# A change to a kernel

A Trainium2 kernel in raw Bass. Each change is traced through the code before it is run; then its result is given, and at the end why.

## The inputs

From the reference program:

~~~python
kernel_name = 'mk_gnn_ffn_d2_gnn_r8_39edf8'
~~~

The reference program's inputs, by name, type and shape:

~~~text
x: float32 [6250, 256]
src: int32 [106250]
dst: int32 [106250]
edge_attr3_1x1: float32 [106250, 1, 1]
L0_gnn_W: float32 [256, 256]
L0_gnn_w_att_src: float32 [1, 4, 64]
L0_gnn_w_att_dst: float32 [1, 4, 64]
L0_ffn_gamma: float32 [256]
L0_ffn_beta: float32 [256]
L0_ffn_Wr: float32 [256, 8]
L0_ffn_br: float32 [8]
L0_ffn_W1: float32 [8, 256, 512]
L0_ffn_b1: float32 [8, 512]
L0_ffn_W2: float32 [8, 512, 256]
L0_ffn_b2: float32 [8, 256]
L1_gnn_W: float32 [256, 256]
L1_gnn_attn_l: float32 [8, 32]
L1_gnn_attn_r: float32 [8, 32]
L1_ffn_Wr: float32 [256, 8]
L1_ffn_br: float32 [8]
L1_ffn_W1: float32 [8, 256, 512]
L1_ffn_b1: float32 [8, 512]
L1_ffn_W2: float32 [8, 512, 256]
L1_ffn_b2: float32 [8, 256]
L1_ffn_gamma: float32 [256]
L1_ffn_beta: float32 [256]
~~~

## The kernel

This version passes the check below. Parts that the changes do not touch are left out, as marked.

~~~python
import concourse.bass as bass
from concourse import mybir
import math
from contextlib import ExitStack, contextmanager
F32 = mybir.dt.float32
BF16 = mybir.dt.bfloat16
F32R = mybir.dt.float32r
I32 = mybir.dt.int32
U32 = mybir.dt.uint32
ALU = mybir.AluOpType
ACT = mybir.ActivationFunctionType
AX = mybir.AxisListType
ENGINE = mybir.EngineType
N = 6250
D = 256
NE = 106250
P = 128
KD = D // P
# ... lines 19 to 22 left out
TB = 125
NB = -(-N // P)
# ... lines 25 to 27 left out
PADN = N + P
NSLOT = 4
AHEAD = 3
G = 104
GT = TILES // G
GTOK = 2 * TB
NG = N // GTOK
E = 8
HID = 512
KH = HID // P
# ... lines 38 to 41 left out
GROUP = 4
# ... lines 43 to 50 left out
ROWS_OF_TILE = 256
SUB = ROWS_OF_TILE // P
NT = (2 * N + E * (ROWS_OF_TILE - 1)) // ROWS_OF_TILE
MOST = -(-N // ROWS_OF_TILE)
REGION = (MOST + 1) * ROWS_OF_TILE
PASSES = ((0, 0), (0, 1), (1, 0))
HEADS = (4, 8)
SBUF_END = 229344
AT_NODES = 24704
AT_W1 = AT_NODES + 20480
AT_W2 = AT_W1 + 4 * E * KD * HID
AT_XP = AT_W2 + 4 * E * KH * D
# ... lines 63 to 81 left out
class Kernel:
# ... lines 83 to 86 left out
    def sem(self, name):
        if name not in self.sems:
            self.sems[name] = self.nc.alloc_semaphore(name=name)
        return self.sems[name]
    def sb(self, name, shape, dt=F32):
        return self.stack.enter_context(self.nc.sbuf_tensor(name, shape, dt))
    def at(self, name, offset, shape, dt=F32):
        return self.nc.alloc_sbuf_tensor_at(name, shape, dt, offset=self.arena + offset)
# ... lines 95 to 102 left out
    def phase(self):
        outer = self.stack
        with ExitStack() as self.stack:
            yield
        self.stack = outer
def emit(nc, a):
# ... lines 109 to 114 stand in the diff
        k.iota_b = k.sb("iota_b", [P, P], BF16)
        k.part = k.sb("part", [P, 1])
        k.ones = k.sb("ones", [P, 1])
        k.eps = k.sb("eps", [P, 1])
        k.seg = k.dram("seg_start_penalty", [TILES, P])
        k.segr = k.dram("seg_end_penalty", [TILES, P])
        k.reld = k.dram("rel_rows", [TILES, P], BF16)
# ... lines 122 to 130 left out
        k.yab = k.dram("yab", [1 + 2 * N + ROWS_OF_TILE, D])
# ... lines 132 to 140 left out
        with k.phase():
            k.arena = -(-(SBUF_END - k.nc.sbuf_bytes_remaining) // 32) * 32
            k.srcE = k.sb("srcE1", [P, TILES], I32)
            k.relE = k.sb("relE1", [P, TILES])
            k.n0 = k.sb("n0_1", [1, TILES], I32)
            k.single_row = k.sb("single_row1", [1, TILES])
            k.first_row = k.sb("first_row1", [1, TILES])
            with k.phase():
# ... lines 149 to 154 stand in the diff
                k.zero = k.sb("zero", [P, 1])
                k.blank = k.sb("blank", [P, SUB, D + 1])
                k.expert = k.sb("f0expert", [1, NT], I32)
                k.tile_row = k.sb("f0tile_row", [1, NT], I32)
                k.stage(middle)
# ... lines 160 to 165 left out
def view(words, at, *dims):
    names = "abcde"[:len(dims)]
    part = words[:, at:at + math.prod(dims)]
    return part.rearrange(f"p ({' '.join(names)}) -> p {' '.join(names)}", **dict(zip(names, dims)))
def rows_of(ap, row):
    return ap[bass.ds(row, ROWS), :].rearrange("(b p) d -> p b d", p=TB)
def row_groups(count, size=None):
    size = size or GROUP
    whole, tail = divmod(count, P)
    groups = [(i * P, min(size, whole - i), 0) for i in range(0, whole, size)]
# ... lines 176 to 183 left out
def begin(k):
    nc, a, H = k.nc, k.a, HEADS[0]
    x = a["x"]
    W = D + 2 * H
    S = lambda name: k.sem(f"begin_{name}")
# ... lines 189 to 193 left out
    k.edst = k.dram("edst0", [PADN, 3 * H], BF16)
    with k.phase():
# ... lines 196 to 219 left out
        psT = [k.ps[:, u, 0:KD * P].rearrange("p (h n) -> p h n", h=KD) for u in range(3)]
        psO = [k.ps[:, 3 + u, 0:W] for u in range(3)]
        psW = k.ps[:, 6, 0:512].rearrange("p (h n) -> p h n", h=KD)
        psA = k.ps[:, 7, 0:KD * 2 * H].rearrange("p (h n) -> p h n", h=KD)
        view = lambda ap: ap.rearrange("(g p) e -> p g e", p=G)
        loads = [(dT[:, :, :], view(a["dst_t"])), (prevT[:, :, :], view(a["dst_prev_t"])),
                 (nextT[:, :, :], view(a["dst_next_t"])), (dE[:, :], a["dst_e"]),
# ... lines 227 to 230 left out
        with nc.Block() as block:
            @block.sync
            def _(sp):
# ... lines 234 to 262 left out
                for g in range(NGRP):
# ... lines 264 to 267 left out
                    if g == NGRP - 5:
                        sp.wait_ge(S("step"), PREP)
                        sp.dma_start(view(k.seg), pen[:, :, :]).then_inc(S("kept"), 16)
                        sp.dma_start(view(k.segr), penr[:, :, :]).then_inc(S("kept"), 16)
                        sp.dma_start(view(k.reld), relT[:, :, :]).then_inc(S("kept"), 16)
# ... lines 273 to 286 left out
            def _(dve):
# ... lines 288 to 296 left out
                    dve.sem_inc(S("pause"), 1)
# ... lines 298 to 301 left out
                    dve.sem_inc(S("pause"), 1)
# ... lines 303 to 310 left out
                def rows(g):
                    u = g % XRING
                    dve.wait_ge(S("rstd"), g + 1)
                    dve.sem_inc(S("pause"), 1)
                    for b, n in blocks(g):
                        nc.vector.tensor_scalar(xb[0:n, u, b, :], xb[0:n, u, b, :], mv[0:n, u, b, 0:1], mv[0:n, u, b, 1:2],
                                                ALU.subtract, ALU.mult).then_inc(S("normed"), 1)
# ... lines 318 to 356 left out
            def _(pe):
# ... lines 358 to 368 left out
                def size(m):
# ... lines 370 to 378 left out
                    pe.sem_inc(S("pause"), 1)
# ... lines 380 to 387 left out
                    pe.sem_inc(S("pause"), 1)
# ... lines 389 to 398 left out
            def _(pool):
                nc.gpsimd.memset(k.acc[:, :, :], 0.0).then_inc(S("cleared"), 1)
                pool.wait_ge(S("zpad"), 1)
                pool.dma_start(k.edst[N:PADN, :], zpad[:, :]).then_inc(S("pad"), 16)
                for g, (row, full, tail) in enumerate(groups):
# ... lines 404 to 409 left out
                    pool.sem_inc(S("pause"), 1)
                    nc.gpsimd.tensor_copy(parts[0:n, u, 0:count, 0, :], value).then_inc(S("part0"), 1)
                    pool.wait_ge(S("part0"), g + 1)
                    nc.gpsimd.tensor_tensor(rest[0:n, u, 0:count, 0, :], value, parts[0:n, u, 0:count, 0, :], ALU.subtract).then_inc(S("rest0"), 1)
# ... lines 414 to 416 left out
                    nc.gpsimd.tensor_tensor(rest[0:n, u, 0:count, 1, :], rest[0:n, u, 0:count, 0, :], parts[0:n, u, 0:count, 1, :], ALU.subtract).then_inc(S("rest1"), 1)
# ... lines 418 to 420 left out
                pool.wait_ge(S("cleared"), 1)
            @block.scalar
            def _(act):
# ... lines 424 to 429 left out
                def size(m):
# ... lines 431 to 433 left out
                def turned(m):
# ... lines 435 to 438 left out
                    nc.scalar.copy(xt[:, m % 3, :, 0:n], psT[m % 3][:, :, 0:n]).then_inc(S("xt"), 1)
                def product(m):
# ... lines 441 to 445 left out
                    nc.scalar.copy(tb[0:n, u, b, :], psO[m % 3][0:n, :]).then_inc(S("row"), 1)
# ... lines 447 to 456 left out
def norm_stats(k, dve, tag, x, stats, mv, out, n):
    for b in range(x.shape[1]):
        last = k.nc.vector.bn_stats(stats[:, b, :], x[:, b, :])
    last.then_inc(k.sem(tag + "_stats"), 1)
def norm_var(k, dve, tag, x, stats, mv, out, n):
    dve.wait_ge(k.sem(tag + "_stats"), n)
    dve.sem_inc(k.sem(tag + "_pause"), 1)
    for b in range(x.shape[1]):
        last = k.nc.vector.bn_aggr(mv[:, b, :], stats[:, b, :])
    last.then_inc(k.sem(tag + "_var"), 1)
def norm_root(k, dve, tag, x, stats, mv, out, n):
    dve.wait_ge(k.sem(tag + "_root"), n)
    dve.sem_inc(k.sem(tag + "_pause"), 1)
    k.nc.vector.reciprocal(mv[:, :, 1:2], mv[:, :, 1:2]).then_inc(k.sem(tag + "_rstd"), 1)
def norm_rows(k, dve, tag, x, stats, mv, out, n, each=None, between=None):
    dve.wait_ge(k.sem(tag + "_rstd"), n)
    for b in range(x.shape[1]):
        last = k.nc.vector.tensor_scalar(out[:, b, :], x[:, b, :], mv[:, b, 0:1], mv[:, b, 1:2], ALU.subtract, ALU.mult)
# ... lines 475 to 484 left out
def root_step(k, tag, act, mv, n):
    act.wait_ge(k.sem(tag + "_var"), n)
    k.nc.scalar.activation(mv[:, :, 1:2], mv[:, :, 1:2], ACT.Sqrt, bias=k.eps[0:TB, :]).then_inc(k.sem(tag + "_root"), 1)
def table1(k):
    nc, a, H = k.nc, k.a, HEADS[1]
    W = D + 2 * H
    S = lambda name: k.sem(f"tab_{name}")
# ... lines 492 to 520 left out
    def rows_of_group(ap, g, at=0):
# ... lines 522 to 535 left out
    def first_x(sp):
        sp.wait_ge(k.sem("ex_up"), 2 * NT)
        for g in range(XRING):
            load_x(sp, g)
    def sync(sp):
# ... lines 541 to 553 left out
        sp.wait_ge(k.sem("ex_w1p"), NT)
# ... lines 555 to 570 left out
    def vector(dve):
        nc.vector.memset(zpad[:, :], 0.0).then_inc(S("zpad"), 1)
        def sums(g):
            u = g % XRING
            dve.wait_ge(S(f"x{u}"), 48 * (g // XRING + 1))
            dve.sem_inc(S("pause"), 1)
            for j in range(2):
# ... lines 578 to 580 left out
                last.then_inc(S("half" if j == 0 else "sum"), 1)
                dve.wait_ge(S("half" if j == 0 else "sum"), g + 1)
                dve.sem_inc(S("pause"), 1)
# ... lines 584 to 589 left out
            dve.sem_inc(S("pause"), 1)
# ... lines 591 to 593 left out
        def rows(g):
# ... lines 595 to 600 left out
            dve.sem_inc(S("pause"), 1)
            for b in range(count):
                nc.vector.tensor_scalar(xn[0:n, g % TRING, b, :], xb[0:n, u, b, :], mv[0:n, u, b, 0:1], mv[0:n, u, b, 1:2],
                                        ALU.subtract, ALU.mult).then_inc(S("normed"), 1)
# ... lines 605 to 620 left out
    def tensor(pe):
        pe.wait_ge(S("w"), 32)
        pe.wait_ge(k.sem("ex_evicted"), NT)
# ... lines 624 to 639 left out
            pe.sem_inc(S("pause"), 1)
# ... lines 641 to 649 left out
            pe.sem_inc(S("pause"), 1)
# ... lines 651 to 659 left out
    def gpsimd(pool):
        pool.wait_ge(S("zpad"), 1)
        pool.dma_start(k.edst[N:PADN, :], zpad[:, :]).then_inc(S("pad"), 16)
        for g in range(NGRP):
# ... lines 664 to 668 left out
            pool.sem_inc(S("pause"), 1)
            nc.gpsimd.tensor_copy(parts[0:n, u, 0:count, 0, :], value).then_inc(S("part0"), 1)
            pool.wait_ge(S("part0"), g + 1)
            nc.gpsimd.tensor_tensor(rest[0:n, u, 0:count, 0, :], value, parts[0:n, u, 0:count, 0, :], ALU.subtract).then_inc(S("rest0"), 1)
# ... lines 673 to 675 left out
            nc.gpsimd.tensor_tensor(rest[0:n, u, 0:count, 1, :], rest[0:n, u, 0:count, 0, :], parts[0:n, u, 0:count, 1, :], ALU.subtract).then_inc(S("rest1"), 1)
# ... lines 677 to 679 left out
    def scalar(act):
# ... lines 681 to 684 left out
        def turned(m):
# ... lines 686 to 690 left out
            nc.scalar.copy(xt[:, m % 3, :, 0:n], psT[m % 3][:, :, 0:n]).then_inc(S("xt"), 1)
        def product(m):
            g, b = block_of[m]
            n, u = sizes[g][b], g % TRING
            act.wait_ge(S("product"), m + 1)
            if b == 0 and g >= TRING:
                act.wait_ge(S(f"stored{u}"), 32 * (g // TRING))
            nc.scalar.copy(tb[0:n, u, b, :], psO[m % 3][0:n, :]).then_inc(S("row"), 1)
# ... lines 699 to 705 stand in the diff
            if b == 0 and g + 2 < NGRP:
                root(g + 2)
            turned(m)
            clear(m)
            if m:
# ... lines 711 to 713 left out
def edges(k, layer):
    nc, a, H = k.nc, k.a, HEADS[layer]
# ... lines 716 to 719 left out
    S = lambda name: k.sem(f"edge{layer}_{name}")
    with k.phase():
# ... lines 722 to 749 left out
        ps = k.ps
        psX, psR, psA, psF = ps[0:R, 4, 0:P], ps[:, 5, 0:R], ps[:, 6, 0:R], ps[:, 7, 0:3]
        psCol, psCol2 = ps[0:R, 4, 256:257], ps[0:R, 4, 258:259]
        psFwd, psBack = ps[0:1, 5, P:P + FLAT], ps[0:1, 5, 320:320 + FLAT]
        flat = lambda ap: ap.rearrange("o (h j) -> o h j", h=H)
        hj = lambda ap: ap.rearrange("p (h j) -> p h j", h=H)
        aggr = [ps[:, q, 0:3 * P].rearrange("p (s n) -> p s n", s=3) for q in range(NSLOT)]
        with nc.Block() as block:
            @block.gpsimd
            def _(pool):
                for c in range(CHUNKS):
# ... lines 761 to 764 left out
                    for j in range(CH):
                        row = k.srcE[:, c * CH + j:c * CH + j + 1].bitcast(U32)
                        nc.gpsimd.indirect_dma_start(
                            g[:, u, j, :], None, k.rows, bass.IndirectOffsetOnAxis(ap=row, axis=0),
# ... lines 769 to 772 left out
            def _(sp):
                def load(c, i, u, used=True):
                    _, at0 = nc.values_load_multi_w_load_instructions(
                        k.n0[0:1, bass.ds(c * CH, CH)], engines=[ENGINE.SP], min_val=0, max_val=N - 1,
                        skip_runtime_bounds_check_because="destinations are nodes, clamped at zero on the chip")
# ... lines 778 to 781 left out
                    sem = S(f"loaded{u}")
                    sp.dma_start(relrow[:, u, :].rearrange("p (o n) -> p o n", o=1),
                                 k.reld[bass.ds(rows, CH), :].rearrange("(o t) e -> o (t e)", o=1).rearrange("(z o) n -> z o n", z=1).to_broadcast([P, 1, CH * P])).then_inc(sem, 16)
                    for h in range(H):
                        sp.dma_start(pen[h * CH:(h + 1) * CH, u, :], k.seg[bass.ds(rows, CH), :]).then_inc(sem, 16)
                        sp.dma_start(penr[h * CH:(h + 1) * CH, u, :], k.segr[bass.ds(rows, CH), :]).then_inc(sem, 16)
                    for j in range(CH):
                        sp.dma_start(edw[:, u, j, :], k.edst[bass.ds(at0[j], P), :]).then_inc(sem, 16)
# ... lines 790 to 794 left out
            def act_scores(act, c, i, u):
                n = c + 1
                def first():
                    gathered(act, c, i, u)
                    act.wait_ge(S("zz0"), n)
                    nc.scalar.copy(hj(esrc[:, :]), g[:, u, :, D:W].rearrange("p j h -> p h j")).then_inc(S("esrc"), 1)
                def small():
                    nc.scalar.copy(relc[:, u, :], k.relE[:, bass.ds(c * CH, CH)]).then_inc(S("relc"), 1)
                    nc.scalar.copy(flat(cpen[:, 0:FLAT])[:, :, 1:CH + 1],
                                   k.single_row[0:1, bass.ds(c * CH, CH)].rearrange("o (z j) -> o z j", z=1).to_broadcast([1, H, CH])).then_inc(S("cpen"), 1)
                def expand():
                    act.wait_ge(S("expanded"), n * 4 + 4)
                    act.wait_ge(S("ce"), n * CE - (CE - 1))
                    nc.scalar.copy(hj(ad[:, :]), psA.rearrange("p (j h) -> p h j", h=H)).then_inc(S("ad"), 1)
                def exps():
                    act.wait_ge(S("diff"), n + 1)
                    nc.scalar.activation(wt[:, u, :], dd[:, :], ACT.Exp).then_inc(S("exp"), 1)
                def factor():
# ... lines 813 to 815 left out
                    nc.scalar.activation(frow[:, D:D + H], ce[:, 1, :], ACT.Exp).then_inc(S("frow"), 1)
# ... lines 817 to 821 left out
                    pe.sem_inc(S("pause"), 1)
# ... lines 823 to 856 left out
            def dve_scores(dve, c, i, u):
                n = c + 1
                scan = nc.vector.tensor_tensor_scan
                def one_hot():
                    loaded(dve, i, u)
                    dve.wait_ge(S("expanded"), n * 4)
                    dve.sem_inc(S("pause"), 1)
                    nc.vector.tensor_scalar(pt[:, :], relrow[:, u, :], k.part[:, :], None, ALU.is_equal).then_inc(S("pt"), 1)
# ... lines 865 to 905 left out
                def diff():
# ... lines 907 to 909 left out
                    nc.vector.tensor_tensor(dd[:, :], ll[:, 0, :], ll[:, 1, :], ALU.subtract).then_inc(S("diff"), 1)
# ... lines 911 to 946 left out
            def message_of(dve, c, u, j):
                nc.vector.tensor_tensor(msg[:, j % NSLOT, :].rearrange("p (h d) -> p h d", h=H), g[:, u, j, 0:D].rearrange("p (h d) -> p h d", h=H),
                                        weight(u, j).to_broadcast([P, H, DH]), ALU.mult).then_inc(S("msg_dve"), 1)
# ... lines 950 to 1013 left out
            def _(dve):
                for q in range(NSLOT):
                    nc.vector.memset(ps[:, q, :], 0.0).then_inc(S("added"), 1)
# ... lines 1017 to 1060 left out
def dispatch(k):
    nc, a, H = k.nc, k.a, HEADS[0]
    DH = D // H
    S = lambda name: k.sem(f"n0_{name}")
# ... lines 1065 to 1089 left out
    before = k.sb("n0before", [P, P], BF16)
# ... lines 1091 to 1102 left out
    ps = k.ps
    psX = [ps[:, q, 0:D + H] for q in range(4)]
    psY = [ps[:, 4 + q, 0:KD * P].rearrange("p (h n) -> p h n", h=KD) for q in range(2)]
# ... lines 1106 to 1113 left out
    def sync(sp):
# ... lines 1115 to 1131 left out
        for g in range(NGRP):
# ... lines 1133 to 1137 left out
            if 3 <= g < 3 + E:
                e = g - 3
                sp.dma_start(k.w1[:, e, :, :], a["L0_ffn_W1"][e].rearrange("(h p) n -> p h n", p=P)).then_inc(S("w"), 16)
                sp.dma_start(k.w2[:, e, :, :], a["L0_ffn_W2"][e].rearrange("(c p) n -> p c n", p=P)).then_inc(S("w"), 16)
# ... lines 1142 to 1151 left out
    def tensor(pe):
        def turn_in(g, b):
# ... lines 1154 to 1159 left out
            nc.tensor.transpose(psX[m % 4][0:n, D:D + H], k.acc[0:H, KD, row:row + n], k.ident[0:H, 0:H]).then_inc(S("turned_in"), 1)
# ... lines 1161 to 1165 left out
            pe.sem_inc(S("pause"), 1)
# ... lines 1167 to 1174 left out
            pe.sem_inc(S("pause"), 1)
# ... lines 1176 to 1198 left out
    def scalar(act):
# ... lines 1200 to 1208 left out
        def rows_again(g, b):
            uy, n, m, nb = g % Y0RING, sizes[g][b], first_block[g] + b, len(sizes[g])
            act.wait_ge(S("y"), m + 1)
            if b == 0:
                nc.scalar.copy(y[0:n, uy, 0:nb, :, D], dest[0:n, m:m + nb, :]).then_inc(S("dest"), 1)
            nc.scalar.copy(y[0:n, uy, b, 1, 0:D], y[0:n, uy, b, 0, 0:D]).then_inc(S("y_again"), 1)
# ... lines 1215 to 1223 left out
        def logit(g):
# ... lines 1225 to 1228 left out
            nc.scalar.copy(logits[0:n, g % 2, 0:nb, :], psL[g % 2][0:n, 0:nb, :]).then_inc(S("logit"), 1)
# ... lines 1230 to 1244 left out
            pool.sem_inc(S("pause"), 1)
# ... lines 1246 to 1250 left out
    def vector(dve):
# ... lines 1252 to 1260 left out
            dve.sem_inc(S("pause"), 1)
# ... lines 1262 to 1272 left out
            dve.sem_inc(S("pause"), 1)
# ... lines 1274 to 1276 left out
        def normalise(g, b):
# ... lines 1278 to 1284 left out
            dve.sem_inc(S("pause"), 1)
            nc.vector.tensor_scalar(y[0:n, uy, b, 0, 0:D], xb[0:n, u, b, :], mv[0:n, u, b, 0:1], mv[0:n, u, b, 1:2],
                                    ALU.subtract, ALU.mult).then_inc(S("y"), 1)
        def route_steps(g):
# ... lines 1289 to 1292 left out
            def bias():
                dve.wait_ge(S("logit"), g + 1)
                nc.vector.tensor_tensor(mine, mine, br[0:n, :, :].to_broadcast([n, nb, E]), ALU.add).then_inc(S("biased"), 1)
            def largest():
                dve.wait_ge(S("biased"), g + 1)
                dve.sem_inc(S("pause"), 1)
# ... lines 1299 to 1303 left out
                dve.sem_inc(S("pause"), 1)
# ... lines 1305 to 1313 left out
                dve.sem_inc(S("pause"), 1)
# ... lines 1315 to 1320 left out
            def slots():
                dve.wait_ge(S("counted"), g + 1)
                dve.wait_ge(S("run"), g + 1)
                nc.vector.tensor_tensor(slot[0:n, 0:nb, :], psC[u][0:n, 0:nb, :], k.run[0:n, :, :].to_broadcast([n, nb, E]), ALU.add).then_inc(S("slot"), 1)
            def pick():
                dve.wait_ge(S("slot"), g + 1)
                dve.sem_inc(S("pause"), 1)
# ... lines 1328 to 1333 left out
                dve.sem_inc(S("pause"), 1)
# ... lines 1335 to 1342 left out
        nc.vector.memset(k.zero[:, :], 0.0).then_inc(S("made"), 1)
# ... lines 1344 to 1348 left out
        for s in range(SUB):
            nc.vector.tensor_scalar(k.blank[:, s, D:D + 1], k.part[:, :], float(1 + 2 * N + s * P), None, ALU.add).then_inc(S("made"), 1)
        nc.vector.tensor_scalar(before[:, :], k.iota[:, :], k.part[:, :], None, ALU.is_gt).then_inc(S("made"), 1)
        nc.vector.tensor_scalar(dest[:, :, 1], k.iota[:, 0:NB], float(P), k.part[:, :], ALU.mult, ALU.add).then_inc(S("dest_made"), 1)
# ... lines 1353 to 1356 left out
        dve.wait_ge(S("made"), 8 + SUB)
# ... lines 1358 to 1377 left out
def nodes1(k):
    nc, H = k.nc, HEADS[1]
    DH = D // H
    S = lambda name: k.sem(f"n1_{name}")
# ... lines 1382 to 1387 left out
    size = lambda m: sizes[block_of[m][0]][block_of[m][1]]
# ... lines 1389 to 1395 left out
    with k.phase():
# ... lines 1397 to 1403 left out
        ps = k.ps
        psX = [ps[:, q, 0:D + H] for q in range(4)]
        psY = [ps[:, 4 + q, 0:KD * P].rearrange("p (h n) -> p h n", h=KD) for q in range(3)]
# ... lines 1407 to 1413 left out
        with nc.Block() as block:
# ... lines 1415 to 1433 left out
            def _(pe):
                def turn_in(m):
# ... lines 1436 to 1440 left out
                    nc.tensor.transpose(psX[m % 4][0:n, D:D + H], k.acc[0:H, KD, m * P:m * P + n], k.ident[0:H, 0:H]).then_inc(S("turned_in"), 1)
# ... lines 1442 to 1446 left out
                    pe.sem_inc(S("pause"), 1)
# ... lines 1448 to 1458 left out
            def _(act):
                def exps(m):
# ... lines 1461 to 1466 left out
                    nc.scalar.activation(ex[0:n, q, :], ex[0:n, q, :], ACT.Exp, scale=-1.0).then_inc(S("exp"), 1)
# ... lines 1468 to 1471 left out
                def place(m):
                    n = size(m)
                    act.wait_ge(S("turned_back"), m + 1)
                    nc.scalar.copy(k.acc[:, 0:KD, m * P:m * P + n], psY[m % 3][:, :, 0:n]).then_inc(S("yt"), 1)
# ... lines 1476 to 1504 left out
            def _(dve):
# ... lines 1506 to 1527 left out
                    dve.sem_inc(S("pause"), 1)
# ... lines 1529 to 1531 left out
                def normalise(g):
# ... lines 1533 to 1540 left out
                    dve.sem_inc(S("pause"), 1)
                    for b in range(nb):
                        nc.vector.tensor_scalar(y[0:n, g % 2, b, :], xb[0:n, u, b, :], mv[0:n, u, b, 0:1], mv[0:n, u, b, 1:2],
                                                ALU.subtract, ALU.mult).then_inc(S("y"), 1)
# ... lines 1545 to 1558 left out
def middle(k):
# ... lines 1560 to 1564 left out
    with k.nc.Block() as block:
        @block.sync
        def _(sp):
# ... lines 1568 to 1572 left out
            sp.wait_ge(k.sem("rt_tables"), 1)
            tile_sync(sp, 0, EARLY)
            table_early(sp)
            tile_sync(sp, EARLY, NT)
# ... lines 1577 to 1601 left out
def route(k):
    nc, a = k.nc, k.a
    S = lambda name: k.sem(f"rt_{name}")
    ones8 = k.sb("rt_ones8", [1, E])
    gap = k.sb("rt_gap", [P, NB, 1])
    e2 = k.sb("rt_e2", [P, NB, 1])
    den = k.sb("rt_den", [P, NB, 1])
# ... lines 1609 to 1612 left out
    begun = k.at("rt_begun", AT_XP + 12 * NT * E, [1, E, MOST])
# ... lines 1614 to 1617 left out
    past = k.at("rt_past", AT_XP, [1, NT, E - 1])
    expertf = k.sb("rt_expertf", [1, NT, 1])
    own = k.at("rt_own", AT_XP + 4 * NT * E, [1, NT, E])
    part = k.at("rt_part", AT_XP + 8 * NT * E, [1, NT, E])
    local = k.sb("rt_local", [1, NT, 1])
    limit = k.sb("rt_limit", [1, NT, 1])
    def sync(sp):
        sp.wait_ge(S("end"), 1)
        _, ends = nc.values_load_multi_w_load_instructions(
            end[0:1, 0:E], engines=[ENGINE.SP], min_val=0, max_val=E * REGION - ROWS_OF_TILE,
            skip_runtime_bounds_check_because="a region has a tile more than its expert can fill")
        for e in range(E):
            sp.dma_start(k.xs[bass.ds(ends[e], ROWS_OF_TILE), :].rearrange("(s p) d -> p s d", p=P),
                         k.blank[:, :, :]).then_inc(S("blanks"), 16)
# ... lines 1632 to 1639 stand in the diff
            chain[0] += 1
            ins.then_inc(S("step"), 1)
            dve.wait_ge(S("step"), chain[0])
        dve.wait_ge(k.sem("n0_run"), k.routed)
        nc.vector.tensor_copy(end[:, :], k.run[0:1, 0, :]).then_inc(S("end"), 1)
        nc.vector.memset(ones8[:, :], 1.0)
        nc.vector.tensor_tensor(gap[:, :, :], k.best[:, :, 1:2], k.best[:, :, 0:1], ALU.subtract).then_inc(S("gap"), 1)
        nc.vector.tensor_scalar(start[:, :], k.iota[0:1, 0:MOST], float(ROWS_OF_TILE), None, ALU.mult)
        link(nc.vector.tensor_scalar(region[:, :], k.iota[0:1, 0:E], float(REGION), None, ALU.mult))
        link(nc.vector.tensor_tensor(count[:, :, 0], k.run[0:1, 0, :], region[:, :], ALU.subtract))
        link(nc.vector.tensor_tensor(begun[:, :, :], start[:, :].rearrange("p (z j) -> p z j", z=1).to_broadcast([1, E, MOST]),
                                     count[:, :, :].to_broadcast([1, E, MOST]), ALU.is_lt))
        link(nc.vector.tensor_reduce(tiles[:, :], begun[:, :, :], AX.X, ALU.add))
        link(nc.vector.tensor_tensor_scan(tiles_upto[:, :], ones8[:, :], tiles[:, :], 0.0, ALU.mult, ALU.add))
        link(nc.vector.tensor_tensor(tiles_before[:, 0, :], tiles_upto[:, :], tiles[:, :], ALU.subtract))
        link(nc.vector.tensor_scalar(last_tile[:, 0, :], tiles[:, :], -1.0, 0.0, ALU.add, ALU.max))
        link(nc.vector.tensor_tensor(past[:, :, :], tiles_upto[0:1, 0:E - 1].rearrange("o (z e) -> o z e", z=1).to_broadcast([1, NT, E - 1]),
                                     k.iota[0:1, 0:NT].rearrange("o (t z) -> o t z", z=1).to_broadcast([1, NT, E - 1]), ALU.is_le))
        link(nc.vector.tensor_reduce(expertf[:, :, 0], past[:, :, :], AX.X, ALU.add))
        link(nc.vector.tensor_copy(k.expert[:, :], expertf[:, :, 0]))
        each = k.iota[0:1, 0:E].rearrange("o (z e) -> o z e", z=1).to_broadcast([1, NT, E])
        link(nc.vector.tensor_tensor(own[:, :, :], each, expertf[:, :, :].to_broadcast([1, NT, E]), ALU.is_equal))
        for value, into in ((tiles_before, local), (last_tile, limit)):
            link(nc.vector.tensor_tensor(part[:, :, :], own[:, :, :], value[0:1, :, :].to_broadcast([1, NT, E]), ALU.mult))
            link(nc.vector.tensor_reduce(into[:, :, 0], part[:, :, :], AX.X, ALU.add))
        link(nc.vector.tensor_tensor(local[:, :, 0], k.iota[0:1, 0:NT], local[:, :, 0], ALU.subtract))
        link(nc.vector.tensor_tensor(local[:, :, 0], local[:, :, 0], limit[:, :, 0], ALU.min))
        link(nc.vector.tensor_scalar(local[:, :, 0], local[:, :, 0], float(ROWS_OF_TILE), None, ALU.mult))
        link(nc.vector.scalar_tensor_tensor(local[:, :, 0], expertf[:, :, 0], float(REGION), local[:, :, 0], ALU.mult, ALU.add))
        link(nc.vector.tensor_copy(k.tile_row[:, :], local[:, :, 0]))
        dve.sem_inc(S("tables"), 1)
        dve.wait_ge(S("e2"), 1)
# ... lines 1672 to 1685 stand in the diff
    dest = k.sb("ex_dest", [P, 4, SUB], I32)
# ... lines 1687 to 1699 stand in the diff
        return which
    def expert_of(engine, t):
        return values_of(engine, k.expert, t, E - 1, "a count of seven comparisons")
    def early(sp):
        sp.dma_start(b1[:, :, :], a["L0_ffn_b1"].rearrange("e p c -> p e c")).then_inc(S("b1"), 16)
# ... lines 1705 to 1707 left out
    def sync(sp, first, last):
        for t in range(first, last):
            if t % 4 == 0:
                at = values_of(ENGINE.SP, k.tile_row, t, E * REGION - ROWS_OF_TILE, "a tile of an expert's region")
# ... lines 1712 to 1714 left out
            sp.dma_start(xs[:, t % 2, :, :], k.xs[bass.ds(at[t % 4], ROWS_OF_TILE), :].rearrange("(s p) d -> p s d", p=P)).then_inc(S(f"xs{t % 2}"), 16)
            if t == 1:
                sp.wait_ge(k.sem("n0_turned_in"), NB)
                for e in range(E):
                    sp.dma_start(b2[:, e, :], a["L0_ffn_b2"][e:e + 1, :].to_broadcast([P, D])).then_inc(S("b2"), 16)
    def gpsimd(pool):
        def spread(t):
            pool.wait_ge(S("evicted"), t + 1)
            if t:
                pool.wait_ge(S(f"stored{(t - 1) % 2}"), 16 * SUB * ((t - 1) // 2 + 1))
            pool.sem_inc(S("pause"), 1)
            for s in range(SUB):
                nc.gpsimd.indirect_dma_start(
                    k.yab, bass.IndirectOffsetOnAxis(ap=dest[:, t % 4, s:s + 1].bitcast(U32), axis=0),
                    out[:, t % 2, s, :], None).then_inc(S(f"stored{t % 2}"), 16)
        pool.wait_ge(S("b1"), 16)
        pool.wait_ge(k.sem("rt_tables"), 1)
        pool.wait_ge(k.sem("n0_w"), 32 * E)
        for t in range(NT):
            q = t % 2
# ... lines 1735 to 1741 stand in the diff
            pool.sem_inc(S("pause"), 1)
            mine = k.w1[:, bass.ds(which[t % 4], 1), :, :].rearrange("p o h n -> p (o h) n")
            nc.gpsimd.tensor_tensor(w1p[:, q, 1, :, :], mine, w1p[:, q, 0, :, :], ALU.subtract).then_inc(S("w1p"), 1)
            if t >= 2:
                spread(t - 2)
        for t in range(NT - 2, NT):
            spread(t)
    def landed(sp):
        for q in range(2):
            sp.wait_ge(S(f"stored{q}"), 16 * SUB * (NT // 2))
    def tensor(pe):
        def turn(t):
            q = t % 2
            pe.wait_ge(S(f"xs{q}"), 16 * (t // 2 + 1))
            pe.sem_inc(S("pause"), 1)
            for s in range(SUB):
# ... lines 1758 to 1760 left out
        def up(t):
# ... lines 1762 to 1764 left out
            for c in range(KH):
                for h in range(KD):
                    for m, (v, w) in enumerate(PASSES):
                        last = nc.tensor.matmul(psH[q][c], w1p[:, q, v, h, c * P:(c + 1) * P], xp[:, q, w, h, :],
                                                start=(h == 0 and m == 0), stop=(h == KD - 1 and m == 2))
                if c % 2:
# ... lines 1771 to 1783 stand in the diff
        turn(0)
        turn(1)
        up(0)
        for t in range(NT):
            if t % 4 == 0:
                which = expert_of(ENGINE.PE, t)
            if t + 2 < NT:
                turn(t + 2)
            if t + 1 < NT:
                up(t + 1)
            down(t, which[t % 4])
    def scalar(act):
        def high(t, e):
            q = t % 2
            nc.scalar.copy(w1p[:, q, 0, :, :], k.w1[:, bass.ds(e, 1), :, :].rearrange("p o h n -> p (o h) n")).then_inc(S("w1_high"), 1)
        def gelu(t):
            q = t % 2
            if t >= 2:
                act.wait_ge(S("down"), t - 1)
            act.wait_ge(S("b1s"), t + 1)
            for c in range(KH):
# ... lines 1805 to 1819 stand in the diff
        for t in range(NT):
            gelu(t)
            if t + 2 < NT:
# ... lines 1823 to 1829 stand in the diff
            q = t % 2
            dve.wait_ge(S("turned"), t + 1)
            if t >= 4:
                dve.wait_ge(S(f"stored{q}"), 16 * SUB * (t // 2 - 1))
            dve.sem_inc(S("pause"), 1)
            nc.vector.tensor_copy(dest[:, t % 4, :], xs[:, q, :, D]).then_inc(S("dest"), 1)
            if t >= 2:
                dve.wait_ge(S("up"), 2 * t - 2)
                dve.sem_inc(S("pause"), 1)
# ... lines 1839 to 1842 left out
            dve.sem_inc(S("pause"), 1)
            nc.vector.tensor_copy(xp[:, q, 0, :, :], xT[:, q, :, :]).then_inc(S("x_high"), 1)
            dve.wait_ge(S("x_high"), t + 1)
            dve.sem_inc(S("pause"), 1)
            nc.vector.tensor_tensor(xp[:, q, 1, :, :], xT[:, q, :, :], xp[:, q, 0, :, :], ALU.subtract).then_inc(S("xp"), 1)
        def evict(t, e):
            q = t % 2
            dve.wait_ge(S("down"), t + 1)
# ... lines 1851 to 1863 stand in the diff
    return sync, tensor, scalar, gpsimd, vector, early, landed
def ffn1(k):
    nc, a = k.nc, k.a
    S = lambda name: k.sem(f"f1_{name}")
    K = 2
    w1 = k.sb("f1w1", [P, K, KD, HID])
    w2 = k.sb("f1w2", [P, K, KH, D])
    w2s = w2
    b1 = k.sb("f1b1", [P, K, KH])
    b2 = k.sb("f1b2", [1, K, D])
# ... lines 1874 to 1892 left out
    hT = k.sb("f1hT", [P, 2, K, KH, GTOK])
    w1p = k.sb("f1w1p", [P, 2, K, KD, HID], F32R)
    w2p = k.sb("f1w2p", [P, 2, K, KH, D], F32R)
    xp = k.sb("f1xp", [P, 2, 2, KD, GTOK], F32R)
    hp = k.sb("f1hp", [P, 2, 2, K, KH, GTOK], F32R)
    ps = k.ps
    psH = [[ps[:, 2 * q + c // 2, (c % 2) * 256:(c % 2) * 256 + GTOK] for c in range(KH)] for q in range(2)]
    psY = [ps[0:TB, 4 + q, 0:2 * D].rearrange("p (t d) -> p t d", t=2) for q in range(2)]
    with nc.Block() as block:
        @block.sync
        def _(sp):
            for dst, src in [(gamma[:, 0, :], a["L1_ffn_gamma"].to_broadcast([TB, D])), (beta[:, 0, :], a["L1_ffn_beta"].to_broadcast([TB, D])),
# ... lines 1905 to 1910 left out
            for j in range(K):
                sp.dma_start(w1[:, j, :, :], a["L1_ffn_W1"][bass.ds(which[j], 1), :, :].rearrange("o (h p) n -> p (o h) n", p=P)).then_inc(S("w"), 16)
                sp.dma_start(w2[:, j, :, :], a["L1_ffn_W2"][bass.ds(which[j], 1), :, :].rearrange("o (c p) n -> p (o c) n", p=P)).then_inc(S("w"), 16)
                sp.dma_start(b1[:, j, :], a["L1_ffn_b1"][bass.ds(which[j], 1), :, :].rearrange("o p c -> p (o c)")).then_inc(S("w"), 16)
                sp.dma_start(b2[:, j, :], a["L1_ffn_b2"][bass.ds(which[j], 1), :]).then_inc(S("w"), 16)
        @block.tensor
        def _(pe):
            for h in range(KD):
                last = nc.tensor.matmul(ps[:, 0, h:h + 1], k.ysum[:, h * P:(h + 1) * P], k.ones[:, :], start=True, stop=True)
# ... lines 1920 to 1922 left out
            for h in range(KD):
                last = nc.tensor.matmul(ps[0:1, 1, 0:E], mean[:, h:h + 1], wr[:, h, :], start=(h == 0), stop=(h == KD - 1))
            last.then_inc(S("logit_ps"), 1)
            pe.wait_ge(S("pair"), 1)
            nc.tensor.matmul(ps[:, 2, 0:K], ones[:, :], pair[:, 0:K], start=True, stop=True).then_inc(S("pcol_ps"), 1)
            pe.wait_ge(S("b2m"), 1)
            for j in range(K):
                last = nc.tensor.matmul(ps[0:TB, 3, 0:D], ones[:, 0:TB], b2m[:, j, :], start=(j == 0), stop=(j == K - 1))
            last.then_inc(S("bias_ps"), 1)
        @block.gpsimd
        def _(pool):
# ... lines 1934 to 1936 left out
            nc.gpsimd.tensor_tensor(w1p[:, 1, :, :, :], w1[:, :, :, :], w1p[:, 0, :, :, :], ALU.subtract).then_inc(S("w1p"), 1)
            pool.wait_ge(S("w1p"), 2)
        @block.scalar
        def _(act):
            act.wait_ge(S("mean_ps"), 1)
            nc.scalar.mul(mean[:, :], ps[:, 0, 0:KD], 1.0 / N).then_inc(S("mean"), 1)
            for n in range(2):
                act.wait_ge(S("shifted"), n + 1)
                nc.scalar.activation(row[:, 2, :], row[:, 1, :], ACT.Exp).then_inc(S("ex"), 1)
            act.wait_ge(S("gap"), 1)
            nc.scalar.activation(pair[:, 3:4], pair[:, 2:3], ACT.Exp).then_inc(S("ex"), 1)
        @block.vector
        def _(dve):
# ... lines 1950 to 1957 left out
            def softmax(n):
                link(nc.vector.tensor_reduce(row[:, 4, 0:1], row[:, 0, :], AX.X, ALU.max))
                nc.vector.tensor_scalar(row[:, 1, :], row[:, 0, :], row[:, 4, 0:1], None, ALU.subtract).then_inc(S("shifted"), 1)
# ... lines 1961 to 1972 left out
            nc.vector.tensor_tensor(pair[:, 2:3], best[:, 1:2], best[:, 0:1], ALU.subtract).then_inc(S("gap"), 1)
# ... lines 1974 to 1983 left out
            nc.vector.tensor_scalar(b2m[:, 1, :], b2[:, 1, :], pcol[0:1, 1:2], None, ALU.mult).then_inc(S("b2m"), 1)
# ... lines 1985 to 1989 left out
    with nc.Block() as block:
# ... lines 1991 to 2012 left out
        def _(pe):
            pe.sem_inc(S("down"), 2)
            pe.sem_inc(S("up"), 2 * K)
            def up(g, q):
                pe.wait_ge(S("xp"), g + 1)
                for j in range(K):
                    pe.wait_ge(S("gelu"), g * K + (j + 1))
# ... lines 2020 to 2025 left out
            def down(g, q):
                pe.wait_ge(S("hp"), g * K + K)
# ... lines 2028 to 2034 left out
                last.then_inc(S("down"), 1)
# ... lines 2036 to 2042 left out
        def _(act):
            act.sem_inc(S("gelu"), 2)
            def gelu(g, q):
                act.wait_ge(S("down"), g + 1)
                for j in range(K):
# ... lines 2048 to 2050 left out
                    last.then_inc(S("gelu"), 1)
                    act.wait_ge(S("gelu"), g * K + (j + 3))
                    act.sem_inc(S("pause"), 1)
                    nc.scalar.copy(hp[:, q, 0, j, :, :], hT[:, q, j, :, :]).then_inc(S("h_high"), 1)
# ... lines 2055 to 2061 left out
        def _(dve):
# ... lines 2063 to 2066 left out
            def finish(g, i, q):
# ... lines 2068 to 2072 left out
                dve.wait_ge(S("down"), n + 2)
                nc.vector.tensor_tensor(yg[:, q, :, :], psY[q], yg[:, q, :, :], ALU.add).then_inc(S("read"), 1)
# ... lines 2075 to 2082 left out
            def split_x(g, q):
                dve.wait_ge(S("up"), g * K + K)
                dve.sem_inc(S("pause"), 1)
# ... lines 2086 to 2088 left out
                dve.sem_inc(S("pause"), 1)
                nc.vector.tensor_tensor(xp[:, q, 1, :, :], mine, xp[:, q, 0, :, :], ALU.subtract).then_inc(S("xp"), 1)
            def split_h(g, q):
                for j in range(K):
                    dve.wait_ge(S("h_high"), g * K + (j + 1))
                    dve.sem_inc(S("pause"), 1)
                    nc.vector.tensor_tensor(hp[:, q, 1, j, :, :], hT[:, q, j, :, :], hp[:, q, 0, j, :, :], ALU.subtract).then_inc(S("hp"), 1)
# ... lines 2096 to 2132 left out
        H = HEADS[layer]
# ... lines 2134 to 2159 left out
~~~

## The check

Each version is built for the chip and then run in the instruction-level simulator with its race detector on. The run must end, and the outputs must be finite and agree with the reference within bounds. A version can fail by a data race, a semaphore race, a deadlock, NaN or inf, wrong values, a read of memory that it has not written, or a refusal by the build. The simulator fills memory that was never written with NaN and refuses most reads of bytes that still belong to an earlier tile.

## Change 1, to the kernel above

~~~diff
--- before.py
+++ after.py
@@ -109,6 +109,7 @@
     k = Kernel(nc, a)
     with k.root:
         k.ps = k.root.enter_context(nc.psum_tensor("ps", [P, 8, 512], F32))
+        k.acc_at = SBUF_END - k.nc.sbuf_bytes_remaining
         k.acc = k.sb("acc", [P, 3, PADN])
         k.ident = k.sb("ident", [P, P])
         k.iota = k.sb("iota", [P, P])
@@ -149,6 +150,7 @@
                 k.sb("arena", [P, (AT_END - 4 * 5 * TILES) // 4])
                 k.w1 = k.at("f0w1", AT_W1, [P, E, KD, HID])
                 k.w2 = k.at("f0w2", AT_W2, [P, E, KH, D])
+                k.w2p = k.nc.alloc_sbuf_tensor_at("f0w2p", [P, E, KH, 2, D], F32R, offset=k.acc_at)
                 k.share = k.sb("share", [P, NB, 2])
                 k.best = k.sb("best", [P, NB, 2])
                 k.run = k.sb("run", [P, 1, E])
@@ -699,7 +701,9 @@
         def clear(m):
             cols = slice(m * CLEAR, min(PADN, (m + 1) * CLEAR))
             if cols.start < PADN:
-                nc.scalar.copy(k.acc[0:H, KD, cols], k.zero[0:H, :].to_broadcast([H, cols.stop - cols.start])).then_inc(S("cleared"), 1)
+                size = cols.stop - cols.start
+                nc.scalar.copy(k.acc[:, 0:KD, cols], k.zero[:, :].rearrange("p (h n) -> p h n", h=1).to_broadcast([P, KD, size])).then_inc(S("cleared"), 1)
+                nc.scalar.copy(k.acc[0:H, KD, cols], k.zero[0:H, :].to_broadcast([H, size])).then_inc(S("cleared"), 1)
         root(0)
         root(1)
         for m, (g, b) in enumerate(block_of):
@@ -1632,8 +1636,13 @@
     def landed(sp):
         sp.wait_ge(S("blanks"), 16 * E)
     def scalar(act):
-        act.wait_ge(S("gap"), 1)
-        nc.scalar.activation(e2[:, :, :], gap[:, :, :], ACT.Exp).then_inc(S("e2"), 1)
+        act.wait_ge(k.sem("n0_w"), 32 * E)
+        act.wait_ge(k.sem("n0_turned_in"), NB)
+        for e in range(E):
+            nc.scalar.copy(k.w2p[:, e, :, 0, :], k.w2[:, e, :, :]).then_inc(S("w2_high"), 1)
+            if e == 0:
+                act.wait_ge(S("gap"), 1)
+                nc.scalar.activation(e2[:, :, :], gap[:, :, :], ACT.Exp).then_inc(S("e2"), 1)
     def vector(dve):
         chain = [0]
         def link(ins):
@@ -1672,14 +1681,16 @@
         link(nc.vector.tensor_scalar(den[:, :, :], e2[:, :, :], 1.0, None, ALU.add))
         link(nc.vector.reciprocal(k.share[:, :, 0:1], den[:, :, :]))
         link(nc.vector.tensor_tensor(k.share[:, :, 1:2], k.share[:, :, 0:1], e2[:, :, :], ALU.mult))
+        for e in range(E):
+            dve.wait_ge(S("w2_high"), e + 1)
+            dve.sem_inc(S("pause"), 1)
+            nc.vector.tensor_tensor(k.w2p[:, e, :, 1, :], k.w2[:, e, :, :], k.w2p[:, e, :, 0, :], ALU.subtract).then_inc(S("w2_low"), 1)
     return sync, scalar, vector, landed
 def experts(k):
     nc, a = k.nc, k.a
     S = lambda name: k.sem(f"ex_{name}")
-    spare = k.acc[:, KD, :]
-    PIECE = -(-PADN // NT)
     b1 = k.sb("ex_b1", [P, E, KH])
-    b2 = view(spare, 0, E, D)
+    b2 = view(k.acc[:, KD, :], 2 * E * KH * D - KD * PADN, E, D)
     gamma = k.sb("ex_gamma", [P, KD])
     beta = k.sb("ex_beta", [P, KD])
     xs = k.sb("ex_xs", [P, 2, SUB, D + 1])
@@ -1687,13 +1698,14 @@
     w1p = k.at("ex_w1p", AT_NODES, [P, 2, 2, KD, HID], F32R)
     b1s = k.sb("ex_b1s", [P, 2, KH])
     xT = k.at("ex_xT", AT_NODES + 16 * KD * HID, [P, 2, KD, ROWS_OF_TILE])
-    hT = view(spare, E * D + 2 * SUB * D, 2, KH, ROWS_OF_TILE)
+    hT = k.at("ex_hT", AT_W2, [P, 2, KH, ROWS_OF_TILE])
+    hp = k.at("ex_hp", AT_W2 + 8 * KH * ROWS_OF_TILE, [P, 2, 2, KH, ROWS_OF_TILE], F32R)
     xp = k.at("ex_xp", AT_XP, [P, 2, 2, KD, ROWS_OF_TILE], F32R)
-    out = view(spare, E * D, 2, SUB, D)
+    out = k.at("ex_out", AT_W2 + 24 * KH * ROWS_OF_TILE, [P, 2, SUB, D])
     ps = k.ps
     psX = [ps[:, q, 0:KD * ROWS_OF_TILE].rearrange("p (h n) -> p h n", h=KD) for q in range(2)]
     psH = [[ps[:, 2 + 2 * q + c // 2, (c % 2) * ROWS_OF_TILE:(c % 2 + 1) * ROWS_OF_TILE] for c in range(KH)] for q in range(2)]
-    psY = [ps[:, 6 + q, 0:SUB * D].rearrange("p (s d) -> p s d", s=SUB) for q in range(2)]
+    psY = ps[:, 6:6 + SUB, :]
     def values_of(engine, table, t, most, why):
         _, which = nc.values_load_multi_w_load_instructions(
             table[0:1, t:t + 4], engines=[engine], min_val=0, max_val=most, skip_runtime_bounds_check_because=why)
@@ -1735,7 +1747,7 @@
             if t % 4 == 0:
                 which = expert_of(ENGINE.Pool, t)
             if t >= 2:
-                pool.wait_ge(S("gelu"), t - 1)
+                pool.wait_ge(S("gelu"), 2 * t - 2)
                 pool.sem_inc(S("pause"), 1)
             nc.gpsimd.tensor_copy(b1s[:, q, :], b1[:, bass.ds(which[t % 4], 1), :].rearrange("p o c -> p (o c)")).then_inc(S("b1s"), 1)
             pool.wait_ge(S("w1_high"), t + 1)
@@ -1771,13 +1783,15 @@
                     last.then_inc(S("up"), 1)
         def down(t, e):
             q = t % 2
-            pe.wait_ge(S("gelu"), t + 1)
-            if t >= 2:
-                pe.wait_ge(S("evicted"), t - 1)
+            pe.wait_ge(S("hp"), 2 * t + 2)
+            if t:
+                pe.wait_ge(S("evicted"), t)
             for s in range(SUB):
                 for c in range(KH):
-                    last = nc.tensor.matmul(psY[q][:, s, :], hT[:, q, c, s * P:(s + 1) * P],
-                                            k.w2[:, bass.ds(e, 1), c, :].rearrange("p o n -> p (o n)"), start=(c == 0), stop=(c == KH - 1))
+                    nc.tensor.matmul(psY[:, s, :], hp[:, q, 0, c, s * P:(s + 1) * P],
+                                     k.w2p[:, bass.ds(e, 1), c, :, :].rearrange("p o v d -> p (o v d)"), start=(c == 0), stop=False)
+                    last = nc.tensor.matmul(psY[:, s, 0:D], hp[:, q, 1, c, s * P:(s + 1) * P],
+                                            k.w2p[:, bass.ds(e, 1), c, 0, :].rearrange("p o d -> p (o d)"), start=False, stop=(c == KH - 1))
             last.then_inc(S("down"), 1)
         pe.wait_ge(k.sem("rt_tables"), 1)
         pe.wait_ge(k.sem("n0_w"), 32 * E)
@@ -1805,15 +1819,17 @@
                 if c % 2 == 0:
                     act.wait_ge(S("up"), 2 * t + 1 + c // 2)
                 last = nc.scalar.activation(hT[:, q, c, :], psH[q][c], ACT.Gelu, bias=b1s[:, q, c:c + 1])
-            last.then_inc(S("gelu"), 1)
-        def clear(t):
-            cols = slice(t * PIECE, min(PADN, (t + 1) * PIECE))
-            nc.scalar.copy(k.acc[:, 0:KD, cols], k.zero[:, :].rearrange("p (h n) -> p h n", h=1).to_broadcast([P, KD, cols.stop - cols.start])).then_inc(S("cleared"), 1)
+                if c % 2:
+                    last.then_inc(S("gelu"), 1)
+                    act.wait_ge(S("gelu"), 2 * t + 1 + c // 2)
+                    act.sem_inc(S("pause"), 1)
+                    nc.scalar.copy(hp[:, q, 0, c - 1:c + 1, :], hT[:, q, c - 1:c + 1, :]).then_inc(S("h_high"), 1)
         act.wait_ge(k.sem("rt_tables"), 1)
         act.wait_ge(k.sem("n0_w"), 32 * E)
         act.wait_ge(k.sem("n0_turned_in"), NB)
         act.wait_ge(k.sem("n0_y"), NB)
         k.rows_kept(act)
+        act.wait_ge(k.sem("rt_w2_low"), E)
         which = expert_of(ENGINE.Activation, 0)
         high(0, which[0])
         high(1, which[1])
@@ -1823,7 +1839,6 @@
                 if (t + 2) % 4 == 0:
                     which = expert_of(ENGINE.Activation, t + 2)
                 high(t + 2, which[(t + 2) % 4])
-            clear(t)
     def vector(dve):
         dve.wait_ge(S("norm"), 32)
         def scale(t):
@@ -1851,13 +1866,26 @@
             if t >= 2:
                 dve.wait_ge(S(f"stored{q}"), 16 * SUB * (t // 2))
             dve.sem_inc(S("pause"), 1)
-            nc.vector.tensor_tensor(out[:, q, :, :], psY[q], b2[:, bass.ds(e, 1), :].to_broadcast([P, SUB, D]), ALU.add).then_inc(S("evicted"), 1)
+            nc.vector.tensor_tensor(out[:, q, :, :], psY[:, :, 0:D], b2[:, bass.ds(e, 1), :].to_broadcast([P, SUB, D]), ALU.add).then_inc(S("half"), 1)
+            dve.wait_ge(S("half"), t + 1)
+            dve.sem_inc(S("pause"), 1)
+            nc.vector.tensor_tensor(out[:, q, :, :], psY[:, :, D:2 * D], out[:, q, :, :], ALU.add).then_inc(S("evicted"), 1)
+        def split_h(t):
+            q = t % 2
+            if t >= 2:
+                dve.wait_ge(S("down"), t - 1)
+            for n in range(2):
+                dve.wait_ge(S("h_high"), 2 * t + n + 1)
+                dve.sem_inc(S("pause"), 1)
+                part = slice(2 * n, 2 * n + 2)
+                nc.vector.tensor_tensor(hp[:, q, 1, part, :], hT[:, q, part, :], hp[:, q, 0, part, :], ALU.subtract).then_inc(S("hp"), 1)
         scale(0)
         scale(1)
         dve.wait_ge(S("b2"), 16 * E)
         for t in range(NT):
             if t % 4 == 0:
                 which = expert_of(ENGINE.DVE, t)
+            split_h(t)
             if t + 2 < NT:
                 scale(t + 2)
             evict(t, which[t % 4])
~~~

### Trace

1. Hunks in order.
- `k.acc_at` records the address just before `acc` is allocated.
- `k.w2p` is an F32R tensor [P, 8, 4, 2, 256] laid over `acc`.
- table1 `clear` also zeroes `acc` planes 0 and 1, and increments `tab_cleared` twice per call.
- The route scalar waits `n0_w` and `n0_turned_in`, copies w2 to the high half, and does its Exp after e=0. The route vector writes the low half (`w2_low`).
- experts: `b2` moves behind w2p; `hT`, `hp` and `out` move to AT_W2; `psY` becomes one buffer over banks 6 and 7.
- The Pool wait becomes `2 * t - 2`; `down` uses `hp` and `w2p`, and waits `hp` and `evicted`.
- `gelu` increments twice per tile and copies the high half; the experts `clear` is removed; a wait on `rt_w2_low` is added.
- `evict` becomes two adds; `split_h` is new.

2. Do the overlays fit? w2p holds 8*4*2*256 = 16384 words. `acc` holds 3*(6250+128) = 19134 words, so w2p ends at word 16384. Planes 0 and 1 take 12756, so w2p uses 3628 words of plane 2. `b2` starts at 16384-12756 = 3628 and takes 2048, ending at 5676 of 6378. There is no overlap. At AT_W2: hT is 8192 bytes, hp starts at 8*4*256 = 8192 and takes 16384, out starts at 24576 and takes 4096. The sum is 28672, within the 32768 bytes of w2. Is the base right? `k.arena` uses the same formula, rounded up to 32. `acc` is the first `k.sb` printed, and nothing printed makes the two differ.

3. Does w2p overwrite `acc` while it is still read? Dispatch reads `acc` in the PE transposes, whose last per block increments `n0_turned_in`. The new scalar waits `act.wait_ge(k.sem("n0_turned_in"), NB)` before the first high copy. The low write waits `w2_high`, so it inherits that order. `n0_w >= 32 * E` covers the 16 DMAs of 16 each, so w2 has landed. The `b2` DMA waits `n0_turned_in` too, and its bytes are disjoint.

4. Can the two queues block each other in route? ACT waits for dispatch loads and PE transposes, neither of which follows route work. After e=0 it waits `gap`, which DVE issues near its start with no wait on ACT. DVE then waits `e2`, later `w2_high` 1 to 8. ACT waits `rt_w2_low >= 8` only in experts, after issuing all eight copies. No cycle appears.

5. hT, hp and out lie on k.w2's bytes. The last readers of k.w2 are the ACT high copies and the DVE subtracts. ACT waits `rt_w2_low, E` before `high` and `gelu`, so its hT and hp writes follow. DVE writes hp low after `h_high`, and writes out after `down`, both downstream of that wait. PE now reads w2p, not k.w2; its first read follows `hp`, which follows `rt_w2_low`.

6. Gelu counts. For t=0, c=1 brings `gelu` to 1 and waits 2*0+1+0 = 1; c=3 brings 2 and waits 2. For t=5: 11 and 12. The copy reads `c-1:c+1`, both written by earlier ACT instructions; the Trainium skill's PSUM page calls the ScalarE queue strict FIFO, and the semaphore sits on the later of the two. The Pool wait at t=2 is 2, which is all of tile 0, the previous user of `b1s[q]`. For t=5 it is 8, which is tile 3 complete. It closes.

7. Ring reuse of hT and hp. `gelu(t)` waits `down >= t-1`, so down(t-2) has completed. down(t-2) waited `hp >= 2(t-2)+2`, so DVE has finished reading hT[q] and PE has finished with hp[q]. `split_h(t)` has the same `down` wait. Its h_high values are 2t+1 and 2t+2, one per copy, and hp rises to 2t+2, which is what `down(t)` waits for.

8. psH reuse: up(t+1) overwrites the banks of tile t-1. PE reaches it after down(t-1), which waited `hp >= 2t`; hp follows h_high, and the second h_high follows all four activations of the tile. The old protection by `gelu` is preserved transitively. The start of `up` (1762 to 1764) is left out.

9. The single psY. down(0) now writes banks 6 and 7 at once. Dispatch's psL and psC declarations are left out; any of their reads feed the routing chain, and PE waits `rt_tables`. down(t) waits `evicted >= t`; `evicted` rises on the second add, after `half`. So both DVE reads of tile t-1 precede the next write, and no bank collision arises.

10. Accumulation. The first matmul has start at c=0 and writes 512 columns, exactly one bank. It clears the whole bank; later matmuls without the flag add. The `0:D` matmul adds hp low times w2 high onto written columns. Columns 256 to 511 hold hp high times w2 low and never receive stop=True. Does that matter? The PSUM page says last_mm has no observable effect, so on the chip the read is sound. The sum is high*high + low*high + high*low, plus b2. `stop=False` against some builder check cannot be settled from the page.

11. Operands: matmul sides are both F32R, with a moving width of 512. Each evict add takes one PSUM input and one SBUF input, both starting at partition 0. The second is in place on identical addresses. All legal.

12. Deadlock in the loop. DVE trip t: split_h(t) needs gelu(t), thus up(t), which PE issues before down(t-1); b1s(t) needs only gelu(t-2). scale(t+2) needs turn(t+2), which PE issues before down(t) and after down(t-1); down(t-1) needs evicted t-1, already done. scale(t+2) also needs stores through tile t-2; Pool issues that spread after w1p(t), whose high copy follows gelu(t-2). evict(t) needs down(t), needing hp(t), which split_h(t) gave, and up(t+1), whose xp came from the previous trip. w1p(t+1) follows spread(t-2) on Pool, needing evicted t-1. At the last trips t+2 is out of range and only split_h and evict remain. No cycle.

13. The moved clear. Does table1's ACT zero w2p while PE reads it? PE begins table1 with `pe.wait_ge(k.sem("ex_evicted"), NT)`, after every down, and `clear(m)` follows `turned(m)`, which copies psT written by PE. The wait inside turned (686 to 690) is left out, but that read needs one. The clear covers all columns to PADN if the loop has enough blocks, as plane 2 already required. The removed experts `clear` had no printed waiter on `ex_cleared`. Double increments on `tab_cleared` come from one in-order queue; lines 711 to 713 are left out, and a wait there would be weaker. The next use of `acc` is in a later Block.

14. Table1 buffers on AT_W2 against the outgoing `out` DMAs: table1 declarations are left out. Its first full x group includes yab rows, so normalised work comes after the stores; `zpad` is issued before, and its place is unseen.

15. Weighing: every printed count agrees. The riskiest new access is w2p over `acc`; it is closed by `act.wait_ge(k.sem("n0_turned_in"), NB)` at the start and `ex_evicted` at the end. What remains is the unseen lines of table1 and the unclosed stop flag. The forecast is a pass.

Verdict before the run: it passes the check (chance of passing: 80 in 100).

### Result

The version was refused by the build.

~~~text
AssertionError: SBUF tensor f0w2p_35876 offset=16481 not aligned to 32
  line 2185, in kernel: emit(nc, aps)
  line 153, in emit: k.w2p = k.nc.alloc_sbuf_tensor_at("f0w2p", [P, E, KH, 2, D], F32R, offset=k.acc_at)
~~~

## Trying a fix

The build refuses `f0w2p` because its offset, 16481, is not a multiple of 32. That offset is `k.acc_at`, which change 1 sets to `SBUF_END - k.nc.sbuf_bytes_remaining` without rounding. With SBUF_END at 229344 the remainder read there is 212863 bytes, so the used space ends one byte past 16480 = 515 * 32. `k.arena` takes the same difference but rounds it up to 32; step 2 saw the rounding and dismissed it. The repair has to supply an aligned address that is also the start of `acc`. The next multiple is 16512, likely where the allocator places `acc`; 16480 would cover the used byte. Rounding belongs where the address is recorded, so that w2p's end still meets `b2`. The new `k.at` offsets build on the rounded arena and are multiples of 32.

~~~diff
--- before.py
+++ after.py
@@ -110,5 +110,5 @@
     with k.root:
         k.ps = k.root.enter_context(nc.psum_tensor("ps", [P, 8, 512], F32))
-        k.acc_at = SBUF_END - k.nc.sbuf_bytes_remaining
+        k.acc_at = -(-(SBUF_END - k.nc.sbuf_bytes_remaining) // 32) * 32
         k.acc = k.sb("acc", [P, 3, PADN])
         k.ident = k.sb("ident", [P, P])
~~~

The offset becomes 16512, a multiple of 32, so this refusal goes. If `acc` starts there too, w2p fills its first 65536 bytes and ends exactly where `b2` begins. The risk is an `acc` that starts 32 bytes lower: w2p would then run over the first eight words of `b2`. The rounded arena in the passing kernel speaks against that. The unclosed stop flag and the unseen lines of table1 remain open. A pass is more likely than not. Chance of passing: 79 in 100.

The patched version read memory that it had not written, or went out of bounds.

~~~text
RuntimeError: Attempt to read data for sbuf tensor acc (id: 6) accessed memory that's potentially conflicting with
  - f0w2p_35876 (line 153, 
~~~

### A second try, on top of the first

The alignment fault is gone; a second one that it hid now shows. A read of `acc` met bytes last written as `f0w2p`; the message is cut before it names the reader. w2p covers 3628 words of plane 2 on all 128 partitions, but the moved `clear` rewrites that plane only on partitions 0 to 7, `0:H`. The likely reader is the addition in `edges`: `aggr` views `ps[:, q, 0:3 * P]` as three planes on every partition, after a memset of whole banks, so it likely updates all of `acc`. In the passing kernel the other 120 partitions of plane 2 held only bytes written through `acc` itself, zeros or the `spare` views. The repair has to return the whole plane to `acc` before that read, so the second copy of `clear` must cover all partitions.

~~~diff
--- before.py
+++ after.py
@@ -704,5 +704,5 @@
                 size = cols.stop - cols.start
                 nc.scalar.copy(k.acc[:, 0:KD, cols], k.zero[:, :].rearrange("p (h n) -> p h n", h=1).to_broadcast([P, KD, size])).then_inc(S("cleared"), 1)
-                nc.scalar.copy(k.acc[0:H, KD, cols], k.zero[0:H, :].to_broadcast([H, size])).then_inc(S("cleared"), 1)
+                nc.scalar.copy(k.acc[:, KD, cols], k.zero[:, :].to_broadcast([P, size])).then_inc(S("cleared"), 1)
         root(0)
         root(1)
~~~

Every column of all three planes is now zeroed on all partitions before the next Block, so no byte of w2p is left for `acc` to read. Counts and order stay: still two increments per call, after the last `down` and every read of `b2`. The risks are that the cut message meant a read of `b2`, should `acc` start elsewhere than 16512, or that table1 uses spare rows of plane 2 in left-out lines. Both look less likely than a pass. Chance of passing: 83 in 100.

The patched version passed the check.

The run confirms the two edits together; it was not made on a chip. It does not show which read the second message meant: the addition in `edges` was a guess at left-out lines. Nor does it prove that `acc` starts at 16512. The patch cures both faults for the check and gives up nothing of the change. The wider copy really writes zeros into the other 120 partitions of plane 2, and adds no wait. After the experts, the only printed read of plane 2 is the transpose in `nodes1`, which takes `k.acc[0:H, KD, ...]`. No printed line carries the stale bytes of the other partitions to an output, so for that second fault the wider copy may do no more than satisfy the check.

## Why change 1 failed

A tensor placed by address as `f0w2p` is here must start on a 32-byte boundary; the rule comes from the message. The allocator's remaining bytes do not promise that, and here they leave an odd byte. In the code printed before the change, only `k.arena`, which rounds, uses them.

For the check, bytes lent to a second tensor must be written again through the first before most reads through it. Earlier `b2`, `hT` and `out` were views of `acc`, so plane 2 never changed owner.

On a chip. The build refuses this version, so no program exists and nothing reaches a chip.

The trace in hindsight. Step 2 went wrong. It asked "Is the base right?", noted that "`k.arena` uses the same formula, rounded up to 32", and closed because "nothing printed makes the two differ". The rounding is itself the printed difference. The step compared sizes and not the alignment of the start. Step 11 checked operand partitions and widths but not the start address of the new `k.w2p`.

Step 13 missed the second fault. It checked that the clear covers the columns "as plane 2 already required", but not the partitions: step 2 had counted 3628 words of plane 2 for w2p, and w2p spans all 128 partitions. What sufficed for views of `acc` did not suffice for a separate tensor. Step 15 repeated both errors: it called w2p over `acc` "closed" by two waits, but waits order the accesses and neither align the start nor write the bytes back.

The size sums of step 2, recounted, hold: 16384 words, 3628 into plane 2, `b2` ending at 5676 of 6378. Step 14's statement that the first full x group includes yab rows rests on no printed load. The printed `first_x` waits only `k.sem("ex_up")`. That step did not decide the result.

To carry over. When a change places a tensor by address, check that address for the 32-byte alignment the builder demands. Where it is computed from the allocator's remaining bytes, compare it with how the kernel's existing placements round the same expression. When the tensor borrows another's bytes, check that each byte which the owner's later reads cover is first written back through the owner, in partitions as well as columns.
